# A change to a kernel

A Trainium2 kernel in raw Bass. Each change is traced through the code before it is run; then its result is given, and at the end why.

## The inputs

From the reference program:

~~~python
kernel_name = 'mk_gnn_preln_d4_gnn_r32_7fdc14'
~~~

The reference program's inputs, by name, type and shape:

~~~text
x: float32 [3125, 128]
src: int32 [53125]
dst: int32 [53125]
edge_type_8: int32 [53125]
edge_weight: float32 [53125]
L0_gnn_W1: float32 [128, 128]
L0_gnn_W2: float32 [128, 128]
L0_gnn_a_s: float32 [128]
L0_gnn_a_t: float32 [128]
L1_gnn_weight: float32 [4, 128, 128]
L1_gnn_w_comp: float32 [8, 4]
L1_gnn_root_weight: float32 [128, 128]
L1_gnn_bias: float32 [128]
L2_gnn_W1: float32 [128, 128]
L2_gnn_b1: float32 [128]
L2_gnn_g1: float32 [128]
L2_gnn_be1: float32 [128]
L2_gnn_W2: float32 [128, 128]
L2_gnn_b2: float32 [128]
L2_gnn_g2: float32 [128]
L2_gnn_be2: float32 [128]
L3_gnn_Wq1: float32 [128, 128]
L3_gnn_bq1: float32 [128]
L3_gnn_Wk1: float32 [128, 128]
L3_gnn_bk1: float32 [128]
L3_gnn_Wv1: float32 [128, 128]
L3_gnn_bv1: float32 [128]
L3_gnn_We1: float32 [1, 128]
L3_gnn_Ws1: float32 [128, 128]
L3_gnn_bs1: float32 [128]
L3_gnn_Wq2: float32 [128, 128]
L3_gnn_bq2: float32 [128]
L3_gnn_Wk2: float32 [128, 128]
L3_gnn_bk2: float32 [128]
L3_gnn_Wv2: float32 [128, 128]
L3_gnn_bv2: float32 [128]
L3_gnn_We2: float32 [1, 128]
L3_gnn_Ws2: float32 [128, 128]
L3_gnn_bs2: float32 [128]
~~~

## The kernel

This version passes the check below. Parts that the changes do not touch are left out, as marked.

~~~python
import concourse.bass as bass
from concourse import mybir
from contextlib import ExitStack
class Tally:
    def __init__(self, sem):
        self.sem, self.n, self.at = sem, 0, None
    def enter(self, i, per):
        self.at = (i, per, self.n)
    def leave(self, trips):
        _, per, start = self.at
        self.n, self.at = start + per * trips, None
    def leave_iteration(self):
        assert self.n - self.at[2] == self.at[1], (self.n - self.at[2], self.at[1])
    def step(self, instruction):
        instruction.then_inc(self.sem, 1)
        self.n += 1
        return self.value()
    def value(self):
        return self.n if self.at is None else self.at[0] * self.at[1] + self.n
def gnn_stack_kernel(nc, A, out):
    f32, bf16, i32, u32 = mybir.dt.float32, mybir.dt.bfloat16, mybir.dt.int32, mybir.dt.uint32
    ALU, ACT, AX = mybir.AluOpType, mybir.ActivationFunctionType, mybir.AxisListType
    ds = bass.ds
    N, D = A["x"].shape
    E = A["src"].shape[0]
    P = 128
    TPG, GPC = 4, 8
    TPC = TPG * GPC
    NCH = -(-E // (P * TPC))
    T = NCH * TPC
    EP = T * P
    NB = 2 * -(-(N + P) // (2 * P))
    NP = NB * P
    NPAIR = NB // 2
    NG = NCH * GPC
    FREE = GPC
    ONE = 2
    HEADS, HD = 4, D // 4
    NREL, NBASE = A["L1_gnn_w_comp"].shape
    BIG = 1e30
    EPS = 1e-5
    LASTROWS = N - (N // P) * P
    FULLB = N // P
    assert NCH * TPC * P - E < P and TPC * HEADS == P
    ctx = ExitStack()
    with ctx:
        ctx.enter_context(nc.allow_non_contiguous_dma(reason="columns of a few vectors, and one value for each window"))
        def sb(name, shape, dt=f32):
            return ctx.enter_context(nc.sbuf_tensor(name, shape, dt))
        def sem(name):
            return ctx.enter_context(nc.semaphore(name))
        def dram(name, shape, dt=f32):
            return nc.dram_tensor(name, shape, dt).ap()
        dpad = dram("dst_padded", (EP + 2,), i32)
# ... lines 55 to 64 left out
        numT = sb("sums_transposed", [P, NP])
        extT = sb("extra_sums_transposed", [8, NP])
# ... lines 67 to 79 left out
        bpen = sb("end_penalty_reversed", [P, NCH, P], bf16)
        prefF = sb("start_seen_penalty", [P, NCH, P], bf16)
        prefB = sb("end_ahead_penalty", [P, NCH, P], bf16)
        penF_row = sb("tile_penalty_forward", [1, NCH, HEADS, TPC + 1], bf16)
        penB_row = sb("tile_penalty_backward_reversed", [1, NCH, HEADS, TPC], bf16)
        cont_row = sb("chunk_continues", [1, NCH])
        baseI = sb("window_base", [1, NCH * GPC], i32)
        nbI = sb("shared_node", [1, NCH], i32)
        Sb = sb("edge_node_onehot", [P, GPC, TPG, P])
        prod = sb("query_key_products", [P, 2, TPG * D])
        msg = sb("messages", [P, 2, TPG, D])
        STa = sb("window_distance", [P, 2, TPG * P], bf16)
        ST = sb("node_edge_onehot", [P, 2, TPG * P])
        drow_sb = sb("dst_in_window_row", [P, 2, (GPC // 2) * TPG * P], bf16)
        qwin = sb("query_window", [P, GPC, 132])
        alpha = sb("scores", [P, HEADS, TPC])
        alphax = sb("scan_scores", [P, HEADS, TPC])
        qwe = sb("query_edge_term", [P, HEADS, TPC])
        am = sb("scores_below_max", [P, HEADS, TPC])
        pe8 = sb("edge_factors", [P, 8, TPC])
        Fs = sb("forward_max", [P, P])
        Bs = sb("backward_max", [P, P])
# ... lines 102 to 104 left out
        SF = sb("tile_forward_max", [1, HEADS, TPC + 1])
# ... lines 106 to 142 left out
        ones_f = sb("ones", [P, P])
        headmask = sb("head_mask", [P, HEADS])
        sel_deg = sb("degree_row_selector", [8, P])
        done_mark = sb("done_mark", [1, 1])
        sbrow = sb("tile_backward_row", [1, P])
        wcomp = sb("relation_coefficients", [P, NREL * NBASE])
        blk2 = sb("transposed_block_next", [P, 2, P])
        ring4 = ring[:].rearrange("p (t w) -> p t w", w=2 * D)
        stage = Sb[:].rearrange("p g t j -> p (g t j)")
        stage2 = [stage[:, 0:1024], stage[:, 1024:2048]]
        hdT = vbuf[:, 0:NP]
        dinvT = ring[:, TPC * D:TPC * D + NP]
        W1nat, W2nat, g1nat, g2nat = (prod[:, 0, m * D:(m + 1) * D] for m in range(4))
        basisW = prod[:, 1, :].rearrange("p (b d) -> p b d", d=D)
        wqT = ST[:, 0, 0:2 * P].rearrange("p (q d) -> p q d", d=P)
        iota_i = numblk[:, 0, :].bitcast(i32)
        dst3 = [ring[:, j * NCH * P:(j + 1) * NCH * P].rearrange("q (c p) -> q c p", p=P) for j in range(3)]
        base_col = ring[0:TPC, 3 * NCH * P:3 * NCH * P + NCH]
        penB_in = ring[0:1, 3 * NCH * P + P:3 * NCH * P + P + NCH * P // 2].bitcast(bf16).rearrange("q (c h t) -> q c h t", h=HEADS, t=TPC)
        src_in = vbuf[0:TPC, 0:NCH * P].rearrange("q (c p) -> q c p", p=P)
        type_in = vbuf[0:TPC, NCH * P:2 * NCH * P].rearrange("q (c p) -> q c p", p=P)
        ew_in = numT[0:TPC, 0:NCH * P].rearrange("q (c p) -> q c p", p=P)
        dst_rel = numT[0:TPC, NCH * P:2 * NCH * P].rearrange("q (c p) -> q c p", p=P)
        drow_out = msg[0:TPC].rearrange("p a t d -> p (a t d)").bitcast(bf16)[:, 0:NCH * P].rearrange("q (c p) -> q c p", p=P)
        wx = hT[:].rearrange("p (b d) -> p b d", d=D)
        QX = [ctx.enter_context(nc.psum_tensor(f"QX{i}", [P, TPG, 256], f32)) for i in range(2)]
        NU = [ctx.enter_context(nc.psum_tensor(f"NU{i}", [P, 512], f32)) for i in range(2)]
        MID = ctx.enter_context(nc.psum_tensor("MID", [P, 512], f32))
        MTB = ctx.enter_context(nc.psum_tensor("MTB", [P, 512], f32))
        QXf = [q[:].rearrange("p t w -> p (t w)") for q in QX]
        names = """consts_ready edges_zeroed edges_loaded dst_copied pads_stored dst_loaded x_zeroed x_loaded
            weights_in1 weights_in2 lanes_ready lanesT_ready lanesT_used drow_stored pen_stored pen_loaded idx_ready
            wT_ready wT_used wmul_ready prep_done src_ready
            dve act_own pool_own
            idx_copied slot_taken k_used v_kept rows_used
            drow_in0 drow_in1 st_ready expand_done prod_done qwe_kept
# ... lines 179 to 182 left out
            blk_copied fin_psum fin_used ext_psum ext_used deg_psum deg_sqrt deg_used fin_ready x_ready
            gsum_psum gsum_ready gsq_ready gcn_done h4_row h4_psum h4_block out_stored0 out_stored1 xo_ready
            numT_ready den_ready hT_all deg_ready""".split()
        S = {n: sem(n) for n in names}
        gathered = [sem(f"gathered{g}") for g in range(GPC)]
        qwin_in = [sem(f"qwin_in{g}") for g in range(GPC)]
        NDL = 16 * (3 * HEADS + TPG + 2)
        STORES = [2, 1, 1, 1, 2, 2]
        NWEIGHTS = 6 + 2 * 10 + 4 + 6
        PER = {False: 8, True: 14}
        SBASE = [0, 4 * NG, 5 * NG, NG, 2 * NG, 3 * NG]
        STB = [16 + 16 * NPAIR * sum(STORES[:n + 1]) for n in range(6)]
        block = ctx.enter_context(nc.Block())
        ATT = [dict(k=0, H=1, table=att0_d, width=132, win=q0_d, ww=4, v0=0),
               dict(k=1, H=HEADS, table=kv_d, width=2 * D, win=q_d, ww=132, v0=D),
               dict(k=2, H=HEADS, table=kv_d, width=2 * D, win=q_d, ww=132, v0=D)]
        LIN = [dict(k=0, table=rel_d, idx=relI), dict(k=1, table=gcn_d, idx=srcI), dict(k=2, table=gcn_d, idx=srcI)]
        ORDER = ["att0", "lin0", "lin1", "lin2", "att1", "att2"]
# ... lines 201 to 203 left out
        def _(sp):
# ... lines 205 to 213 left out
            for name, to in (("src", src_in.bitcast(i32)), ("edge_type_8", type_in.bitcast(i32)), ("edge_weight", ew_in)):
# ... lines 215 to 218 left out
                sp.dma_start(to[rows:rows + 1, NCH - 1, 0:E - full - rows * P],
                             A[name][full + rows * P:E].unsqueeze(0)).then_inc(S["edges_loaded"], 16)
            sp.wait_ge(S["dst_copied"], 16)
            sp.wait_ge(S["pads_stored"], 32)
            for j in range(3):
                v = dpad[j:j + EP].rearrange("(c t p) -> t c p", t=TPC, p=P)
                for h in range(HEADS):
                    sp.dma_start(dst3[j].bitcast(i32)[TPC * h:TPC * h + TPC], v).then_inc(S["dst_loaded"], 16)
            bv = dpad[1:EP + 1].rearrange("(c t p) -> t c p", t=TPC, p=P)
            for r in range(TPG):
                sp.dma_start(base_col.bitcast(i32)[r::TPG, :], bv[::TPG, :, 0]).then_inc(S["dst_loaded"], 16)
            sp.dma_start(baseI[:], dpad[1:EP + 1].rearrange("(g q) -> g q", q=TPG * P)[:, 0].unsqueeze(0)).then_inc(S["dst_loaded"], 16)
            sp.dma_start(nbI[:], dpad[0:EP].rearrange("(c q) -> c q", q=TPC * P)[:, 0].unsqueeze(0)).then_inc(S["dst_loaded"], 16)
            sp.wait_ge(S["lanes_ready"], 1)
            sp.dma_start(drow.rearrange("(c t p) -> t c p", t=TPC, p=P), drow_out).then_inc(S["stored0"], 16)
            sp.wait_ge(S["lanes_ready"], 2)
            sp.dma_start(penrow_d[0].rearrange("c t -> t c"), prefF[0:TPC, :, P - 1]).then_inc(S["stored1"], 16)
            sp.dma_start(penrow_d[1].rearrange("c t -> t c"), prefB[0:TPC, :, 0]).then_inc(S["pen_stored"], 16)
# ... lines 237 to 241 left out
            def store_tables(n, parts):
                with sp.Fori(0, NPAIR) as i:
                    for k in range(2):
                        sp.wait_ge(S["staged"], ONE + 2 * NPAIR * n + 2 * i + k + 1)
                        for m, (table, width, off) in enumerate(parts):
                            ins = sp.dma_start(table[ds((2 * i + k) * P, P), :], stage2[k][:, off:off + width])
                            ins.then_inc(S[f"stored{k}"], 16)
            def attention_inputs(a):
                b = att_base(a)
                with sp.Fori(0, NCH) as c:
                    for g in range(GPC):
                        if g % (GPC // 2) == 0:
                            half = g // (GPC // 2)
                            sp.wait_ge(S["st_ready"], ONE + b + GPC * c)
                            sp.dma_start(drow_sb[:, half, :], drow[ds(c * TPC * P + half * TPC * P // 2, TPC * P // 2)]
                                         .unsqueeze(0).broadcast_to([P, TPC * P // 2])).then_inc(S[f"drow_in{half}"], 16)
                        base = sp.value_load(baseI[0:1, ds(c * GPC + g, 1)], min_val=0, max_val=N)
                        sp.wait_ge(S["expand_done"], ONE + b + GPC * c)
                        sp.dma_start(qwin[:, g, 0:a["ww"]], a["win"][ds(base, P), :]).then_inc(qwin_in[g], 16)
            store_tables(0, [(att0_d, 132, 0), (q0_d, 4, 129)])
            sp.wait_ge(S["stored0"], STB[0])
            sp.wait_ge(S["stored1"], STB[0])
            attention_inputs(ATT[0])
            store_tables(1, [(rel_d.rearrange("(n r) d -> n (r d)", r=NREL), NREL * D, 0)])
            store_tables(2, [(gcn_d, D, 0)])
# ... lines 267 to 277 left out
        def _(pool):
# ... lines 279 to 284 left out
            last.then_inc(S["edges_zeroed"], 1)
            pool.iota(iota_i, [[1, P]], base=0, channel_multiplier=0).then_inc(S["consts_ready"], 1)
            pool.iota(iota_pi[:], [[1, 1]], base=0, channel_multiplier=1).then_inc(S["consts_ready"], 1)
            pool.memset(ones_row[:], 1.0)
            pool.memset(eps_t[:], EPS).then_inc(S["consts_ready"], 1)
# ... lines 290 to 299 left out
            pool.memset(delta_ext0[:], 0.0)
            pool.memset(extT[:], 0.0).then_inc(S["consts_ready"], 1)
            def gathers(n, table, width, idx, free, base):
                pool.wait_ge(S["stored0"], STB[n])
                pool.wait_ge(S["stored1"], STB[n])
                rows = ring[:, 0:TPC * width].rearrange("p (t w) -> p t w", w=width)
                HG = GPC // 2
                def copy_indices(c, half, done):
                    if half:
                        pool.wait_ge(S[free[-1]], base[-1] + FREE + GPC * c)
                        pool.sem_inc(S["slot_taken"], 1)
                    elif done is not None:
                        for g in range(HG):
                            pool.wait_ge(gathered[g], 16 * TPG * (n * NCH + done))
                            pool.sem_inc(S["slot_taken"], 1)
                    pool.tensor_copy(idx_slot[:, HG * TPG * half:HG * TPG * (half + 1)],
                                     idx[:, ds(c * TPC + HG * TPG * half, HG * TPG)]).then_inc(S["idx_copied"], 1)
# ... lines 317 to 345 left out
        def _(act):
# ... lines 347 to 349 left out
            act.wait_ge(S["consts_ready"], 1)
            act.dma_start(dpad[0:1].unsqueeze(0), pads_sb[0:1, 0:1]).then_inc(S["pads_stored"], 16)
            act.dma_start(dpad[E + 1:EP + 2].unsqueeze(0), pads_sb[0:1, 1:EP + 2 - E]).then_inc(S["pads_stored"], 16)
            def load(dst, src):
                act.dma_start(dst, src).then_inc(S["weights_in1"], 16)
# ... lines 355 to 374 left out
            SC = HD ** -0.5
# ... lines 376 to 389 left out
            def deviations(m):
                act.wait_ge(S["stats_ready"], m + 1)
                act.activation(rstd[:], mv[:, :, 1], ACT.Sqrt, bias=eps_t[:]).then_inc(S["sqrt_done"], 1)
            def normed_blocks(i, k, m):
                act.wait_ge(S["hT_psum"], ONE + NB * m + 2 * i)
                act.activation(hrow[:, k, :], xN[:, ds(2 * i + k, 1), :].rearrange("p a d -> p (a d)"), ACT.Relu,
                               bias=nbias[:, ds(2 * i + k, 1)], scale=rstd[:, ds(2 * i + k, 1)]).then_inc(S["h_row"], 1)
            def stage_table(i, k, n):
                act.wait_ge(S["tab_psum"], ONE + NB * n + 2 * i + k + 1)
                act.wait_ge(S[f"stored{k}"], (STB[n - 1] if n else 16) + i * (16 * STORES[n]))
                if n == 0:
                    act.copy(stage2[k][:, 0:132], QXf[k][:, 0:132]).then_inc(S["tab_kept"], 1)
                elif n == 1:
                    act.copy(stage2[k][:, 0:NREL * D], QXf[k][:, 0:NREL * D]).then_inc(S["staged"], 1)
                elif n in (2, 3):
                    act.activation(stage2[k][:, 0:D], QXf[k][:, 0:D], ACT.Copy,
                                   scale=dinvN[:, ds(2 * i + k, 1)]).then_inc(S["staged"], 1)
                else:
                    act.copy(stage2[k][:, 0:388], QXf[k][:, 0:388]).then_inc(S["staged"], 1)
            def norm_tables(m, n):
                deviations(m)
                act.wait_ge(S["norm_ready"], m + 1)
                with act.Fori(0, NPAIR) as i:
                    for k in range(2):
                        normed_blocks(i, k, m)
                    for k in range(2):
                        stage_table(i, k, n)
            def attention(a):
# ... lines 418 to 424 left out
                def targets_and_values(c, g):
                    if g % (GPC // 2) == 0:
                        act.wait_ge(S[f"drow_in{g // (GPC // 2)}"], 16 * cb + 16 * (c + 1))
                    q = g % (GPC // 2) * TPG * P
                    act.wait_ge(S["expand_done"], ONE + b + GPC * c + max(g - 1, 0))
                    own.step(act.activation(STa[:, g % 2, :], drow_sb[:, g // (GPC // 2), q:q + TPG * P], ACT.Abs,
                                            bias=neg_iota_p[:]))
# ... lines 432 to 439 left out
                def edge_terms(c, g):
                    act.wait_ge(S["k_used"], (a["k"] - 1) * (NG + FREE) + FREE + GPC * c + g + 1)
                    act.wait_ge(S["alpha_ready"], ONE + cb + c)
                    act.copy(qwe[:, :, TPG * g:TPG * (g + 1)].rearrange("p h t -> p t h"),
                             QX[g % 2][:, :, D:D + HEADS]).then_inc(S["qwe_kept"], 1)
                def front(c):
                    for g in range(GPC):
                        targets_and_values(c, g)
                        if L3 and g:
                            edge_terms(c, g - 1)
                    if L3:
                        edge_terms(c, GPC - 1)
                def exponentials(c):
                    act.wait_ge(S["am_ready"], ONE + cb + c + 1)
                    act.wait_ge(S["nu_ready"], ONE + b + GPC * c)
                    rws = H if L3 else 2
                    act.activation(pe8[:, 0:rws, :], am[:, 0:rws, :], ACT.Exp).then_inc(S["p_ready"], 1)
                    act.wait_ge(S["fac_psum"], cb + c + 1)
                    act.wait_ge(S["rescaled"], ONE + cb + c)
                    act.activation(facs[:, 0:1], MTB[:, P:P + 1], ACT.Exp)
                    ex = 8 if L3 else 3
                    act.activation(facs[0:ex, 1:2], MTB[0:ex, P + 1:P + 2], ACT.Exp).then_inc(S["fac_ready"], 1)
                front(0)
                with act.Fori(0, NCH - 1) as c:
# ... lines 464 to 469 left out
            def copy_blocks(i, k, f, src):
                b = ds((2 * i + k) * P, P)
                act.wait_ge(S["fin_psum"], ONE + NB * f + 2 * i)
                if f in (1, 3, 4):
                    act.copy(blkT[:, k, :], hT[:, b])
                if f in (3, 4):
                    act.copy(extblk[:, k, :], extT[:, b])
                act.copy(numblk[:, k, :], src[:, b]).then_inc(S["blk_copied"], 1)
# ... lines 478 to 495 left out
            def graph_norm(j):
                act.wait_ge(S["numT_ready"], 3 + j)
                act.activation(vbuf[:, 0:N], numT[:, 0:N], ACT.Identity, accum_out=small[:, 0:1]).then_inc(S["gsum_ready"], 1)
                act.wait_ge(S["gsq_ready"], 2 * j + 1)
                act.activation(vbuf[:, 0:N], numT[:, 0:N], ACT.Square, bias=small[:, 2:3], accum_out=small[:, 3:4]
                               ).then_inc(S["gsum_ready"], 1)
                act.wait_ge(S["gsum_psum"], 2 * j + 2)
                act.activation(small[:, 4:5], MTB[:, 1:2], ACT.Sqrt, bias=eps_t[:], scale=1.0 / (N * D)).then_inc(S["sqrt_done"], 1)
                act.wait_ge(S["gsq_ready"], 2 * j + 2)
                act.activation(hT[:], numT[:], ACT.Relu, bias=small[:, 7:8], scale=small[:, 6:7]).then_inc(S["hT_all"], 1)
            graph_norm(0)
            act.wait_ge(S["hT_all"], 1)
# ... lines 508 to 532 left out
        def _(dve):
# ... lines 534 to 536 left out
            def then(ins):
                dve.wait_ge(d.sem, d.step(ins))
            def tt(o, x, y, op):
                return dve.tensor_tensor(o, x, y, op)
# ... lines 541 to 551 left out
            dve.wait_ge(S["edges_loaded"], 16 * 9)
            dve.tensor_copy(src_in, src_in.bitcast(i32)).then_inc(S["src_ready"], 1)
            dve.tensor_copy(type_in, type_in.bitcast(i32)).then_inc(S["src_ready"], 1)
            dve.wait_ge(S["weights_in1"], 16 * NWEIGHTS)
            for q in range(2):
                dve.tensor_scalar(WeH8[q][:, 4:8], headmask[:], wecol[:, q:q + 1], None, ALU.mult).then_inc(S["we_ready"], 1)
            dve.wait_ge(S["dst_loaded"], NDL)
            i3 = [x.bitcast(i32) for x in dst3]
            then(tt(dst_rel, i3[1][0:TPC], base_col.bitcast(i32).unsqueeze(2).broadcast_to([TPC, NCH, P]), ALU.subtract))
# ... lines 561 to 575 left out
            dve.tensor_copy(dstP[:], NU[0][:, 0:T])
            dve.tensor_copy(startP[:], NU[1][:, 0:T]).then_inc(S["idx_ready"], 2)
            dve.memset(numT[:], 0.0).then_inc(S["zeroed"], 1)
            dve.wait_ge(S["pen_loaded"], 16 * 2 * HEADS)
            then(dve.tensor_copy(penB_row[:].rearrange("q c h t -> q (c h) t")[:, :, ::-1],
# ... lines 581 to 584 left out
            def norm_stats(m):
                for b in range(NB):
                    last = dve.bn_stats(stats[:, b, :], xN[:, b, :])
                then(last)
                for b in range(NB):
                    last = dve.bn_aggr(mv[:, b, :], stats[:, b, :])
                last.then_inc(S["stats_ready"], 1)
                dve.wait_ge(S["sqrt_done"], m + 1 + (2 if m == 3 else 0))
                then(dve.reciprocal(rstd[:], rstd[:]))
                dve.scalar_tensor_tensor(nbias[:], mv[:, :, 0], -1.0, rstd[:], ALU.mult, ALU.mult).then_inc(S["norm_ready"], 1)
            def transposed_block(i, k, m, n, to):
                dve.wait_ge(S["hT_psum"], ONE + NB * m + 2 * i + k + 1)
                if n:
                    dve.tensor_copy(hT[:, ds((2 * i + k) * P, P)], NU[k][:, 256:384])
                dve.wait_ge(S["tab_psum"], ONE + NB * n + 2 * i)
                dve.tensor_copy(to[:, k, :], NU[k][:, 256:384]).then_inc(S["hT_block"], 1)
            def norm_tables(m, n):
                norm_stats(m)
                with dve.Fori(0, NPAIR) as i:
                    for k in range(2):
                        transposed_block(i, k, m, n, blkT)
                    if n == 0:
                        for k in range(2):
                            dve.wait_ge(S["tab_kept"], 2 * i + k + 1)
                            dve.tensor_copy(wx[:, ds(2 * i + k, 1), :].rearrange("p a d -> p (a d)"), QXf[k][:, 0:D])
                            tt(stage2[k][:, 132:133], stage2[k][:, 130:131], stage2[k][:, 131:132], ALU.max
                               ).then_inc(S["staged"], 1)
            def attention(a):
                b, cb, H = att_base(a), a["k"] * NCH, a["H"]
                L3 = a["k"] > 0
                LN = P
# ... lines 616 to 627 left out
                def products(c, g):
                    dve.wait_ge(S["expand_done"], ONE + b + GPC * c + g + 1)
                    dve.wait_ge(gathered[g], gb + 16 * TPG * (c + 1))
                    if g >= 2:
                        dve.wait_ge(d.sem, d.value())
                    tt(prod[:, g % 2, :].rearrange("p (t w) -> p t w", w=D), QX[g % 2][:, :, 0:D],
                       rows[:, TPG * g:TPG * g + TPG, 0:D], ALU.mult).then_inc(S["k_used"], 1)
                def head_sums(c, g):
                    dve.wait_ge(S["k_used"], kb + GPC * c + g + 1)
                    d.step(dve.tensor_reduce(
                        alphax[:, :, TPG * g:TPG * g + TPG].rearrange("p h t -> p t h"),
                        prod[:, g % 2, :].rearrange("p (t h d) -> p t h d", t=TPG, h=HEADS), AX.X, ALU.add))
                def at(x, c):
                    return x[:, c, :] if isinstance(c, int) else x[:, ds(c, 1), :].rearrange("p a d -> p (a d)")
                def softmax_factors(c, shared):
                    def onehots(g0, g1):
                        for g in range(g0, g1):
                            tt(Sb[:, g], iota_j[:].unsqueeze(1).broadcast_to([P, TPG, P]),
                               dstP[:, ds(c * TPC + TPG * g, TPG)].unsqueeze(2).broadcast_to([P, TPG, P]),
                               ALU.is_equal).then_inc(S["s_ready"], 1)
                    if L3:
                        dve.wait_ge(S["qwe_kept"], ONE + (a["k"] - 1) * NG + GPC * c + GPC)
                        then(tt(am[:], qwe[:], ewP[:, ds(c * TPC, TPC)].unsqueeze(1).broadcast_to([P, HEADS, TPC]), ALU.mult))
                        tt(alpha[:], am[:], alphax[:], ALU.add).then_inc(S["alpha_ready"], 1)
                        dve.wait_ge(S["alpha_ready"], ONE + cb + c + 1)
                        scan_in = alpha
                    else:
                        dve.wait_ge(S["expand_done"], ONE + b + GPC * c + GPC)
                        dve.wait_ge(S["v_kept"], vb + GPC * c + GPC)
                        qx = QXf[0][:, 0:4 * TPC].rearrange("p (t w) -> p t w", w=4)
# ... lines 658 to 660 left out
                    onehots(0, 2)
                    dve.wait_ge(S["xT_ready"], cb + c + 1)
                    fp = at(fpen, c)
                    bp = at(bpen, c)
# ... lines 665 to 667 left out
                    onehots(2, 4)
                    dve.wait_ge(S["rows_ready"], cb + c + 1)
                    then(dve.tensor_copy(rin[:, :, 1:TPC + 1], MID[0:1, P:P + LN].rearrange("p (h t) -> p h t", h=HEADS)))
                    penF = penF_row[:, ds(c, 1), :, :].rearrange("p a h t -> p (a h t)")
# ... lines 672 to 680 left out
                    onehots(4, 6)
                    dve.wait_ge(S["cols_ready"], cb + c + 1)
                    pf = at(prefF, c)
                    pb = at(prefB, c)
# ... lines 685 to 687 left out
                    onehots(6, 8)
                    dve.wait_ge(S["MT_ready"], cb + c + 1)
                    mt = MTB[:, 0:LN].rearrange("p (h t) -> p h t", h=HEADS)
                    last = tt(am[:, 0:H, :], alpha[:, 0:H, :], mt[:, 0:H, :], ALU.subtract)
# ... lines 692 to 703 left out
                    dve.tensor_copy(rin[:, 0:HEADS, 0:1], SF[:, 0:HEADS, TPC:TPC + 1])
                    dve.wait_ge(S["fac_ready"], cb + c + 1)
                    dve.wait_ge(S["nu_used"], ONE + b + GPC * c)
                    dve.tensor_scalar(numT[:, ds(shared, 1)], numT[:, ds(shared, 1)], facs[:, 0:1], None, ALU.mult)
                    dve.tensor_scalar(extT[0:ex, ds(shared, 1)], extT[0:ex, ds(shared, 1)], facs[0:ex, 1:2], None, ALU.mult
                                      ).then_inc(S["rescaled"], 1)
                    dve.wait_ge(S["p_ready"], cb + c + 1)
                    if L3:
                        tt(pe8[:, HEADS:2 * HEADS, :], pe8[:, 0:HEADS, :],
                           ewP[:, ds(c * TPC, TPC)].unsqueeze(1).broadcast_to([P, HEADS, TPC]), ALU.mult).then_inc(S["factors_ready"], 1)
                    else:
                        tt(pe8[:, 1, :], pe8[:, 1, :], startP[:, ds(c * TPC, TPC)], ALU.mult).then_inc(S["factors_ready"], 1)
                    dve.wait_ge(S["rescaled"], ONE + cb + c + 1)
                def add_sums(c, g, base):
                    dve.wait_ge(S["nu_ready"], ONE + b + GPC * c + g + 1)
                    dve.wait_ge(S["nu_used"], ONE + b + GPC * c + g)
                    w = ds(base[g], P)
                    tt(numT[:, w], numT[:, w], NU[g % 2][:, 0:P], ALU.add)
                    tt(extT[0:ex, w], extT[0:ex, w], NU[g % 2][0:ex, P:2 * P], ALU.add).then_inc(S["nu_used"], 1)
                def messages(c, g):
                    dve.wait_ge(S["v_kept"], vb + GPC * c + g + 1)
                    dve.wait_ge(S["nu_ready"], ONE + b + GPC * c + max(g - 1, 0))
                    v = vals[:, TPG * g:TPG * g + TPG, 0:D].rearrange("p t (h d) -> p t h d", h=H)
                    f = pe8[:, 0:H, TPG * g:TPG * g + TPG].rearrange("p h t -> p t h").unsqueeze(3).broadcast_to([P, TPG, H, D // H])
                    tt(msg[:, g % 2].rearrange("p t (h d) -> p t h d", h=H), v, f, ALU.mult).then_inc(S["msg_ready"], 1)
                def chunk(c, ahead):
                    base = [dve.value_load(baseI[0:1, ds(c * GPC + g, 1)], min_val=0, max_val=N) for g in range(GPC)]
                    shared = dve.value_load(nbI[0:1, ds(c, 1)], min_val=0, max_val=N)
                    softmax_factors(c, shared)
                    for g in range(GPC):
                        messages(c, g)
                        if g:
                            add_sums(c, g - 1, base)
                        if ahead and L3:
                            products(c + 1, g)
                            if g:
                                head_sums(c + 1, g - 1)
                    if ahead and L3:
                        head_sums(c + 1, GPC - 1)
                    add_sums(c, GPC - 1, base)
                if L3:
                    for g in range(GPC):
                        products(0, g)
                        if g:
                            head_sums(0, g - 1)
                    head_sums(0, GPC - 1)
# ... lines 750 to 754 left out
                chunk(NCH - 1, False)
                dve.wait_ge(S["nu_used"], ONE + b + NG)
            def linear(p):
                b = p["k"] * NG
                for k in range(2):
                    dve.wait_ge(S[f"stored{k}"], STB[1 + p["k"]])
                with dve.Fori(0, NCH) as c:
                    base = [dve.value_load(baseI[0:1, ds(c * GPC + g, 1)], min_val=0, max_val=N) for g in range(GPC)]
                    for g in range(GPC):
                        if g == 0:
                            dve.wait_ge(S["rows_used"], p["k"] * (NG + FREE) + FREE + GPC * c)
                        tt(Sb[:, g], iota_j[:].unsqueeze(1).broadcast_to([P, TPG, P]),
                           dstP[:, ds(c * TPC + TPG * g, TPG)].unsqueeze(2).broadcast_to([P, TPG, P]),
                           ALU.is_equal).then_inc(S["s_ready"], 1)
                    for g in range(GPC):
                        dve.wait_ge(S["rows_used"], p["k"] * (NG + FREE) + FREE + GPC * c + g + 1)
                        dve.wait_ge(S["lin_used"], ONE + b + GPC * c + g)
                        w = ds(base[g], P)
                        tt(numT[:, w], numT[:, w], NU[g % 2][:, 0:P], ALU.add).then_inc(S["lin_used"], 1)
                dve.wait_ge(S["lin_used"], ONE + b + NG)
            def extras():
                dve.wait_ge(S["ext_psum"], EXT[0] + 1)
                EXT[0] += 1
                then(dve.tensor_copy(exN[:].rearrange("p b e -> p (b e)"), MID[:, 0:8 * NB]))
            EXT = [0]
            dve.wait_ge(S["x_loaded"], 32)
# ... lines 781 to 818 left out
            with dve.Fori(0, NPAIR) as i:
                for k in range(2):
                    xb = xN[:, ds(2 * i + k, 1), :].rearrange("p a d -> p (a d)")
                    dve.wait_ge(S["fin_psum"], ONE + NB + 2 * i + k + 1)
                    dve.scalar_tensor_tensor(xb, NU[k][:, 0:P], 0.0, xb, ALU.max, ALU.add).then_inc(S["fin_used"], 1)
            dve.wait_ge(S["fin_used"], ONE + 2 * NB)
            then(dve.memset(numT[:], 0.0))
            norm_tables(2, 2)
            def graph_layer(j):
# ... lines 828 to 832 left out
                then(tt(numT[:], numT[:], hdT, ALU.add))
                tt(numT[:], numT[:], dinvT, ALU.mult).then_inc(S["numT_ready"], 1)
                dve.wait_ge(S["gsum_ready"], 2 * j + 1)
                bc, gc, bec = (gcol[:, 3 * j + m:3 * j + m + 1] for m in range(3))
                dve.scalar_tensor_tensor(small[:, 1:2], bc, float(N), small[:, 0:1], ALU.mult, ALU.add
                                         ).then_inc(S["gsum_done"], 1)
                dve.wait_ge(S["gsum_psum"], 2 * j + 1)
                dve.scalar_tensor_tensor(small[:, 2:3], MTB[:, 0:1], -1.0 / (N * D), bc, ALU.mult, ALU.add).then_inc(S["gsq_ready"], 1)
                dve.wait_ge(S["sqrt_done"], 3 + j + 1)
                then(dve.reciprocal(small[:, 5:6], small[:, 4:5]))
# ... lines 843 to 849 left out
            with dve.Fori(0, NPAIR) as i:
                for k in range(2):
                    xb = xN[:, ds(2 * i + k, 1), :].rearrange("p a d -> p (a d)")
                    dve.wait_ge(S["fin_psum"], ONE + 2 * NB + 2 * i + k + 1)
                    tt(xb, NU[k][:, 0:P], xb, ALU.add).then_inc(S["fin_used"], 1)
            dve.wait_ge(S["fin_used"], ONE + 3 * NB)
            then(dve.memset(extT[:], 0.0))
            norm_tables(3, 4)
            for j in range(2):
# ... lines 859 to 863 left out
                with dve.Fori(0, NPAIR) as i:
                    d.enter(i, 2 + 2 * j)
                    for k in range(2):
# ... lines 867 to 871 left out
                        if j == 0:
                            dve.wait_ge(S["hT_psum"], ONE + 4 * NB + 2 * i)
                            tt(hrow[:, k, :], tmpA[:, k, :], NU[k][:, P:2 * P], ALU.add).then_inc(S["h_row"], 1)
                        else:
                            then(tt(tmpA[:, k, :], tmpA[:, k, :], NU[k][:, P:2 * P], ALU.add))
# ... lines 877 to 887 left out
        def _(pe):
            I = ident
            for name in ("expand_done", "nu_ready", "hT_psum", "tab_psum", "fin_psum"):
                pe.sem_inc(S[name], ONE)
            def mm(o, l, r, start=True, stop=True):
                return pe.matmul(o, l, r, start=start, stop=stop)
            pe.wait_ge(S["ident_ready"], 1)
# ... lines 895 to 923 left out
            def transpose_row(i, k, m, n):
                pe.wait_ge(S["h_row"], ONE + NB * m + 2 * i + k + 1)
                pe.wait_ge(S["hT_block"], ONE + NB * n + 2 * i)
                pe.transpose(NU[k][:, 256:384], hrow[:, k, :], I[:]).then_inc(S["hT_psum"], 1)
            def table_block(i, k, n, block):
                pe.wait_ge(S["hT_block"], ONE + NB * n + 2 * i + k + 1)
# ... lines 930 to 943 left out
            def norm_tables(m, n):
                with pe.Fori(0, NPAIR) as i:
                    for k in range(2):
                        transpose_row(i, k, m, n)
                    for k in range(2):
                        table_block(i, k, n, blkT)
            def attention(a):
                b, cb, H = att_base(a), a["k"] * NCH, a["H"]
                L3 = a["k"] > 0
                LN = P
                ex = 8 if L3 else 3
                kb = (a["k"] - 1) * (NG + FREE) + FREE
                sb0 = SBASE[a["k"]]
                def expand(c, g):
                    pe.wait_ge(S["st_ready"], ONE + b + GPC * c + g + 1)
                    pe.wait_ge(qwin_in[g], 16 * cb + 16 * (c + 1))
                    if L3:
                        pe.wait_ge(S["k_used"], kb + GPC * c + max(g - 1, 0))
                        pe.wait_ge(S["qwe_kept"], ONE + (a["k"] - 1) * NG + GPC * c + max(g - 1, 0))
                    elif g == 0:
                        pe.wait_ge(S["am_ready"], ONE + cb + c)
                    for t in range(TPG):
                        to = QX[g % 2][:, t, 0:132] if L3 else QXf[0][:, 4 * (TPG * g + t):4 * (TPG * g + t) + 4]
                        last = mm(to, ST[:, g % 2, t * P:(t + 1) * P], qwin[:, g, 0:a["ww"]])
                    last.then_inc(S["expand_done"], 1)
                def softmax_moves(c):
                    pe.wait_ge(S["alpha_ready"], ONE + cb + c + 1)
                    x = (alpha if L3 else alphax)[:].rearrange("p h t -> p (h t)")
                    pe.transpose(MID[:, 0:P], x, I[:]).then_inc(S["xT_ready"], 1)
                    pe.wait_ge(S["scans_ready"], cb + c + 1)
                    mm(MID[0:1, P:2 * P], Fs[:, P - 1:P], I[:])
                    mm(MID[0:1, 2 * P:3 * P], Bs[:, 0:1], I[:]).then_inc(S["rows_ready"], 1)
                    pe.wait_ge(S["rowscan_ready"], cb + c + 1)
                    mm(MID[:, 384:385], before_row[:], ones_row[:, 0:1])
                    mm(MID[:, 385:386], after_row[:], ones_row[:, 0:1]).then_inc(S["cols_ready"], 1)
                    pe.wait_ge(S["M_ready"], cb + c + 1)
                    pe.transpose(MTB[:, 0:P], Ms[:], I[:]).then_inc(S["MT_ready"], 1)
                    pe.wait_ge(S["delta_ready"], cb + c + 1)
                    mm(MTB[:, P:P + 1], delta_feat[:], ones_row[:, 0:1])
                    mm(MTB[0:ex, P + 1:P + 2], (delta_ext3 if L3 else delta_ext0)[:, 0:ex], ones_row[:, 0:1]
                       ).then_inc(S["fac_psum"], 1)
                    pe.wait_ge(S["factors_ready"], cb + c + 1)
                def window_sums(c, g):
                    pe.wait_ge(S["s_ready"], sb0 + GPC * c + g + 1)
                    pe.wait_ge(S["nu_used"], ONE + b + GPC * c + max(g - 1, 0))
                    for t in range(TPG):
                        mm(NU[g % 2][0:ex, P:2 * P], pe8[:, 0:ex, TPG * g + t], Sb[:, g, t, :], t == 0, t == TPG - 1)
                    pe.wait_ge(S["msg_ready"], ONE + b + GPC * c + g + 1)
                    for t in range(TPG):
                        last = mm(NU[g % 2][:, 0:P], msg[:, g % 2, t, :], Sb[:, g, t, :], t == 0, t == TPG - 1)
                    last.then_inc(S["nu_ready"], 1)
                for g in range(GPC):
                    expand(0, g)
                with pe.Fori(0, NCH - 1) as c:
                    softmax_moves(c)
                    for g in range(GPC):
# ... lines 1000 to 1004 left out
            def linear(p, n):
                b, sb0 = p["k"] * NG, SBASE[3 + p["k"]]
                rows = ring[:, 0:TPC * D].rearrange("p (t w) -> p t w", w=D)
                pe.sem_inc(S["rows_used"], FREE)
                with pe.Fori(0, NCH) as c:
                    for g in range(GPC):
                        pe.wait_ge(gathered[g], n * 16 * TPG * NCH + 16 * TPG * (c + 1))
                        pe.wait_ge(S["s_ready"], sb0 + GPC * c + g + 1)
                        pe.wait_ge(S["lin_used"], ONE + b + GPC * c + max(g - 1, 0))
                        for t in range(TPG):
                            last = mm(NU[g % 2][:, 0:P], rows[:, TPG * g + t, :], Sb[:, g, t, :], t == 0, t == TPG - 1)
                        last.then_inc(S["rows_used"], 1)
            def transposes_of_extras(j):
                pe.wait_ge(S["numT_ready"], (1, 5, 6)[j])
                for b in range(NB):
                    last = pe.transpose(MID[:, 8 * b:8 * b + 8], extT[:, b * P:(b + 1) * P], I[0:8, 0:8])
                last.then_inc(S["ext_psum"], 1)
            def finish_block(i, k, f):
# ... lines 1023 to 1041 left out
            def self_loops(j):
                for q in range(13):
                    if q > 1:
                        pe.wait_ge(S["gcn_pre_used"], 13 * j + q - 1)
                    if q == 0:
                        pe.wait_ge(S["staged"], ONE + NB * (3 + j))
                    mm(QXf[q % 2][:, 0:256], (G1T, G2T)[j][:], hT[:, 256 * q:256 * q + 256]).then_inc(S["gcn_pre_psum"], 1)
            def graph_sums(j):
                pe.wait_ge(S["gsum_done"], j + 1)
                mm(MTB[:, 0:1], ones_f[:], small[:, 1:2]).then_inc(S["gsum_psum"], 1)
                pe.wait_ge(S["gsum_ready"], 2 * j + 2)
                mm(MTB[:, 1:2], ones_f[:], small[:, 3:4]).then_inc(S["gsum_psum"], 1)
            norm_tables(0, 0)
            attention(ATT[0])
# ... lines 1056 to 1059 left out
            for q in range(13):
                pe.wait_ge(S["deg_sqrt"], max(q, 1))
                mm(QXf[q % 2][:, 0:256], sel_deg[:], extT[:, 256 * q:256 * q + 256]).then_inc(S["deg_psum"], 1)
            norm_tables(1, 1)
            linear(LIN[0], 1)
# ... lines 1065 to 1095 left out
def kernel(**inputs):
# ... lines 1097 to 1102 left out
    for name, value in inputs.items():
        a = _np.ascontiguousarray(value)
        arrays[f"in_{name}_dram"] = a
        args[name] = nc.dram_tensor(f"in_{name}_dram", a.shape, _mybir.dt.from_np(a.dtype), kind="ExternalInput").ap()
    out = nc.dram_tensor("out_0_dram", inputs["x"].shape, _mybir.dt.float32, kind="ExternalOutput").ap()
# ... lines 1108 to 1111 left out
~~~

## The check

Each version is built for the chip and then run in the instruction-level simulator with its race detector on. The run must end, and the outputs must be finite and agree with the reference within bounds. A version can fail by a data race, a semaphore race, a deadlock, NaN or inf, wrong values, a read of memory that it has not written, or a refusal by the build. The simulator fills memory that was never written with NaN and refuses most reads of bytes that still belong to an earlier tile.

## Change 1, to the kernel above

~~~diff
--- before.py
+++ after.py
@@ -33,8 +33,9 @@
     NP = NB * P
     NPAIR = NB // 2
     NG = NCH * GPC
+    QS = 2
     FREE = GPC
-    ONE = 2
+    ONE = 8
     HEADS, HD = 4, D // 4
     NREL, NBASE = A["L1_gnn_w_comp"].shape
     BIG = 1e30
@@ -83,7 +84,7 @@
         penF_row = sb("tile_penalty_forward", [1, NCH, HEADS, TPC + 1], bf16)
         penB_row = sb("tile_penalty_backward_reversed", [1, NCH, HEADS, TPC], bf16)
         cont_row = sb("chunk_continues", [1, NCH])
-        baseI = sb("window_base", [1, NCH * GPC], i32)
+        baseI = sb("window_base", [1, NCH * TPC], i32)
         nbI = sb("shared_node", [1, NCH], i32)
         Sb = sb("edge_node_onehot", [P, GPC, TPG, P])
         prod = sb("query_key_products", [P, 2, TPG * D])
@@ -91,7 +92,7 @@
         STa = sb("window_distance", [P, 2, TPG * P], bf16)
         ST = sb("node_edge_onehot", [P, 2, TPG * P])
         drow_sb = sb("dst_in_window_row", [P, 2, (GPC // 2) * TPG * P], bf16)
-        qwin = sb("query_window", [P, GPC, 132])
+        qwin = sb("query_window", [P, QS, TPG, 132])
         alpha = sb("scores", [P, HEADS, TPC])
         alphax = sb("scan_scores", [P, HEADS, TPC])
         qwe = sb("query_edge_term", [P, HEADS, TPC])
@@ -146,13 +147,13 @@
         done_mark = sb("done_mark", [1, 1])
         sbrow = sb("tile_backward_row", [1, P])
         wcomp = sb("relation_coefficients", [P, NREL * NBASE])
-        blk2 = sb("transposed_block_next", [P, 2, P])
         ring4 = ring[:].rearrange("p (t w) -> p t w", w=2 * D)
         stage = Sb[:].rearrange("p g t j -> p (g t j)")
         stage2 = [stage[:, 0:1024], stage[:, 1024:2048]]
         hdT = vbuf[:, 0:NP]
         dinvT = ring[:, TPC * D:TPC * D + NP]
         W1nat, W2nat, g1nat, g2nat = (prod[:, 0, m * D:(m + 1) * D] for m in range(4))
+        blk2 = prod[:, 0, 0:2 * P].rearrange("p (k n) -> p k n", n=P)
         basisW = prod[:, 1, :].rearrange("p (b d) -> p b d", d=D)
         wqT = ST[:, 0, 0:2 * P].rearrange("p (q d) -> p q d", d=P)
         iota_i = numblk[:, 0, :].bitcast(i32)
@@ -169,6 +170,7 @@
         NU = [ctx.enter_context(nc.psum_tensor(f"NU{i}", [P, 512], f32)) for i in range(2)]
         MID = ctx.enter_context(nc.psum_tensor("MID", [P, 512], f32))
         MTB = ctx.enter_context(nc.psum_tensor("MTB", [P, 512], f32))
+        EX = [MID, MTB]
         QXf = [q[:].rearrange("p t w -> p (t w)") for q in QX]
         names = """consts_ready edges_zeroed edges_loaded dst_copied pads_stored dst_loaded x_zeroed x_loaded
             weights_in1 weights_in2 lanes_ready lanesT_ready lanesT_used drow_stored pen_stored pen_loaded idx_ready
@@ -186,10 +188,10 @@
         S = {n: sem(n) for n in names}
         gathered = [sem(f"gathered{g}") for g in range(GPC)]
         qwin_in = [sem(f"qwin_in{g}") for g in range(GPC)]
-        NDL = 16 * (3 * HEADS + TPG + 2)
+        NDL = 16 * (3 * HEADS + 3)
         STORES = [2, 1, 1, 1, 2, 2]
         NWEIGHTS = 6 + 2 * 10 + 4 + 6
-        PER = {False: 8, True: 14}
+        PER = {False: 8 + (TPG - 1) * GPC, True: 14 + (TPG - 1) * GPC}
         SBASE = [0, 4 * NG, 5 * NG, NG, 2 * NG, 3 * NG]
         STB = [16 + 16 * NPAIR * sum(STORES[:n + 1]) for n in range(6)]
         block = ctx.enter_context(nc.Block())
@@ -225,9 +227,8 @@
                 for h in range(HEADS):
                     sp.dma_start(dst3[j].bitcast(i32)[TPC * h:TPC * h + TPC], v).then_inc(S["dst_loaded"], 16)
             bv = dpad[1:EP + 1].rearrange("(c t p) -> t c p", t=TPC, p=P)
-            for r in range(TPG):
-                sp.dma_start(base_col.bitcast(i32)[r::TPG, :], bv[::TPG, :, 0]).then_inc(S["dst_loaded"], 16)
-            sp.dma_start(baseI[:], dpad[1:EP + 1].rearrange("(g q) -> g q", q=TPG * P)[:, 0].unsqueeze(0)).then_inc(S["dst_loaded"], 16)
+            sp.dma_start(base_col.bitcast(i32), bv[:, :, 0]).then_inc(S["dst_loaded"], 16)
+            sp.dma_start(baseI[:], dpad[1:EP + 1].rearrange("(g q) -> g q", q=P)[:, 0].unsqueeze(0)).then_inc(S["dst_loaded"], 16)
             sp.dma_start(nbI[:], dpad[0:EP].rearrange("(c q) -> c q", q=TPC * P)[:, 0].unsqueeze(0)).then_inc(S["dst_loaded"], 16)
             sp.wait_ge(S["lanes_ready"], 1)
             sp.dma_start(drow.rearrange("(c t p) -> t c p", t=TPC, p=P), drow_out).then_inc(S["stored0"], 16)
@@ -255,9 +256,10 @@
                             sp.wait_ge(S["st_ready"], ONE + b + GPC * c)
                             sp.dma_start(drow_sb[:, half, :], drow[ds(c * TPC * P + half * TPC * P // 2, TPC * P // 2)]
                                          .unsqueeze(0).broadcast_to([P, TPC * P // 2])).then_inc(S[f"drow_in{half}"], 16)
-                        base = sp.value_load(baseI[0:1, ds(c * GPC + g, 1)], min_val=0, max_val=N)
-                        sp.wait_ge(S["expand_done"], ONE + b + GPC * c)
-                        sp.dma_start(qwin[:, g, 0:a["ww"]], a["win"][ds(base, P), :]).then_inc(qwin_in[g], 16)
+                        sp.wait_ge(S["expand_done"], ONE + b + GPC * c + g - QS)
+                        for t in range(TPG):
+                            base = sp.value_load(baseI[0:1, ds(c * TPC + TPG * g + t, 1)], min_val=0, max_val=N)
+                            sp.dma_start(qwin[:, g % QS, t, 0:a["ww"]], a["win"][ds(base, P), :]).then_inc(qwin_in[g], 16)
             store_tables(0, [(att0_d, 132, 0), (q0_d, 4, 129)])
             sp.wait_ge(S["stored0"], STB[0])
             sp.wait_ge(S["stored1"], STB[0])
@@ -714,12 +716,17 @@
                     else:
                         tt(pe8[:, 1, :], pe8[:, 1, :], startP[:, ds(c * TPC, TPC)], ALU.mult).then_inc(S["factors_ready"], 1)
                     dve.wait_ge(S["rescaled"], ONE + cb + c + 1)
-                def add_sums(c, g, base):
+                def add_sums(c, g):
                     dve.wait_ge(S["nu_ready"], ONE + b + GPC * c + g + 1)
                     dve.wait_ge(S["nu_used"], ONE + b + GPC * c + g)
-                    w = ds(base[g], P)
-                    tt(numT[:, w], numT[:, w], NU[g % 2][:, 0:P], ALU.add)
-                    tt(extT[0:ex, w], extT[0:ex, w], NU[g % 2][0:ex, P:2 * P], ALU.add).then_inc(S["nu_used"], 1)
+                    for t in range(TPG):
+                        w = ds(dve.value_load(baseI[0:1, ds(c * TPC + TPG * g + t, 1)], min_val=0, max_val=N), P)
+                        u = slice(t * P, (t + 1) * P)
+                        tt(numT[:, w], numT[:, w], NU[g % 2][:, u], ALU.add)
+                        last = tt(extT[0:ex, w], extT[0:ex, w], EX[g % 2][0:ex, u], ALU.add)
+                        if t < TPG - 1:
+                            then(last)
+                    last.then_inc(S["nu_used"], 1)
                 def messages(c, g):
                     dve.wait_ge(S["v_kept"], vb + GPC * c + g + 1)
                     dve.wait_ge(S["nu_ready"], ONE + b + GPC * c + max(g - 1, 0))
@@ -727,20 +734,19 @@
                     f = pe8[:, 0:H, TPG * g:TPG * g + TPG].rearrange("p h t -> p t h").unsqueeze(3).broadcast_to([P, TPG, H, D // H])
                     tt(msg[:, g % 2].rearrange("p t (h d) -> p t h d", h=H), v, f, ALU.mult).then_inc(S["msg_ready"], 1)
                 def chunk(c, ahead):
-                    base = [dve.value_load(baseI[0:1, ds(c * GPC + g, 1)], min_val=0, max_val=N) for g in range(GPC)]
                     shared = dve.value_load(nbI[0:1, ds(c, 1)], min_val=0, max_val=N)
                     softmax_factors(c, shared)
                     for g in range(GPC):
                         messages(c, g)
                         if g:
-                            add_sums(c, g - 1, base)
+                            add_sums(c, g - 1)
                         if ahead and L3:
                             products(c + 1, g)
                             if g:
                                 head_sums(c + 1, g - 1)
                     if ahead and L3:
                         head_sums(c + 1, GPC - 1)
-                    add_sums(c, GPC - 1, base)
+                    add_sums(c, GPC - 1)
                 if L3:
                     for g in range(GPC):
                         products(0, g)
@@ -759,7 +765,7 @@
                 for k in range(2):
                     dve.wait_ge(S[f"stored{k}"], STB[1 + p["k"]])
                 with dve.Fori(0, NCH) as c:
-                    base = [dve.value_load(baseI[0:1, ds(c * GPC + g, 1)], min_val=0, max_val=N) for g in range(GPC)]
+                    d.enter(c, (TPG - 1) * GPC)
                     for g in range(GPC):
                         if g == 0:
                             dve.wait_ge(S["rows_used"], p["k"] * (NG + FREE) + FREE + GPC * c)
@@ -769,8 +775,14 @@
                     for g in range(GPC):
                         dve.wait_ge(S["rows_used"], p["k"] * (NG + FREE) + FREE + GPC * c + g + 1)
                         dve.wait_ge(S["lin_used"], ONE + b + GPC * c + g)
-                        w = ds(base[g], P)
-                        tt(numT[:, w], numT[:, w], NU[g % 2][:, 0:P], ALU.add).then_inc(S["lin_used"], 1)
+                        for t in range(TPG):
+                            w = ds(dve.value_load(baseI[0:1, ds(c * TPC + TPG * g + t, 1)], min_val=0, max_val=N), P)
+                            last = tt(numT[:, w], numT[:, w], NU[g % 2][:, t * P:(t + 1) * P], ALU.add)
+                            if t < TPG - 1:
+                                then(last)
+                        last.then_inc(S["lin_used"], 1)
+                    d.leave_iteration()
+                d.leave(NCH)
                 dve.wait_ge(S["lin_used"], ONE + b + NG)
             def extras():
                 dve.wait_ge(S["ext_psum"], EXT[0] + 1)
@@ -956,7 +968,7 @@
                 sb0 = SBASE[a["k"]]
                 def expand(c, g):
                     pe.wait_ge(S["st_ready"], ONE + b + GPC * c + g + 1)
-                    pe.wait_ge(qwin_in[g], 16 * cb + 16 * (c + 1))
+                    pe.wait_ge(qwin_in[g], 16 * TPG * cb + 16 * TPG * (c + 1))
                     if L3:
                         pe.wait_ge(S["k_used"], kb + GPC * c + max(g - 1, 0))
                         pe.wait_ge(S["qwe_kept"], ONE + (a["k"] - 1) * NG + GPC * c + max(g - 1, 0))
@@ -964,7 +976,7 @@
                         pe.wait_ge(S["am_ready"], ONE + cb + c)
                     for t in range(TPG):
                         to = QX[g % 2][:, t, 0:132] if L3 else QXf[0][:, 4 * (TPG * g + t):4 * (TPG * g + t) + 4]
-                        last = mm(to, ST[:, g % 2, t * P:(t + 1) * P], qwin[:, g, 0:a["ww"]])
+                        last = mm(to, ST[:, g % 2, t * P:(t + 1) * P], qwin[:, g % QS, t, 0:a["ww"]])
                     last.then_inc(S["expand_done"], 1)
                 def softmax_moves(c):
                     pe.wait_ge(S["alpha_ready"], ONE + cb + c + 1)
@@ -987,10 +999,10 @@
                     pe.wait_ge(S["s_ready"], sb0 + GPC * c + g + 1)
                     pe.wait_ge(S["nu_used"], ONE + b + GPC * c + max(g - 1, 0))
                     for t in range(TPG):
-                        mm(NU[g % 2][0:ex, P:2 * P], pe8[:, 0:ex, TPG * g + t], Sb[:, g, t, :], t == 0, t == TPG - 1)
+                        mm(EX[g % 2][0:ex, t * P:(t + 1) * P], pe8[:, 0:ex, TPG * g + t], Sb[:, g, t, :])
                     pe.wait_ge(S["msg_ready"], ONE + b + GPC * c + g + 1)
                     for t in range(TPG):
-                        last = mm(NU[g % 2][:, 0:P], msg[:, g % 2, t, :], Sb[:, g, t, :], t == 0, t == TPG - 1)
+                        last = mm(NU[g % 2][:, t * P:(t + 1) * P], msg[:, g % 2, t, :], Sb[:, g, t, :])
                     last.then_inc(S["nu_ready"], 1)
                 for g in range(GPC):
                     expand(0, g)
@@ -1012,7 +1024,7 @@
                         pe.wait_ge(S["s_ready"], sb0 + GPC * c + g + 1)
                         pe.wait_ge(S["lin_used"], ONE + b + GPC * c + max(g - 1, 0))
                         for t in range(TPG):
-                            last = mm(NU[g % 2][:, 0:P], rows[:, TPG * g + t, :], Sb[:, g, t, :], t == 0, t == TPG - 1)
+                            last = mm(NU[g % 2][:, t * P:(t + 1) * P], rows[:, TPG * g + t, :], Sb[:, g, t, :])
                         last.then_inc(S["rows_used"], 1)
             def transposes_of_extras(j):
                 pe.wait_ge(S["numT_ready"], (1, 5, 6)[j])
~~~

### Trace

**Step 1. The diff, hunk by hunk.**
1. `QS = 2` is new, and `ONE` goes from 2 to 8.
2. `baseI` becomes `[1, NCH * TPC]`, one base per tile.
3. `qwin` goes from `[P, GPC, 132]` to `[P, QS, TPG, 132]`: two slots of four tiles.
4. `blk2` becomes a view of `prod[:, 0, 0:2 * P]`.
5. `EX = [MID, MTB]` names two PSUM banks for the extra sums.
6. `NDL` becomes `16 * (3 * HEADS + 3)`, and `PER` grows by `(TPG - 1) * GPC`.
7. `base_col` is loaded by one DMA. `baseI` is loaded at a stride of `P`.
8. SP's `qwin` loads: four DMAs a group into slot `g % QS`, behind a new `expand_done` bound.
9. DVE's `add_sums` does four pairs of adds, reading `NU` and `EX`. The `chunk` base list goes.
10. DVE's `linear` does four adds a group, with `d.enter` and `d.leave`.
11. PE's `expand` waits `16 * TPG` per chunk on `qwin_in[g]` and reads `qwin[:, g % QS, t, ...]`.
12. PE's `window_sums` and `linear` write separate column blocks per tile, with no accumulation.

**Step 2. `ONE = 8`.** Printed waits and the `pe.sem_inc(S[name], ONE)` line use the name, so the offset moves on both sides. For G = 0 the new SP bound is 8 + 0 - 2 = 6, non-negative. The other increments by `ONE` are not printed. No mismatch is visible.

**Step 3. Startup loads.** Does `NDL` match the issued DMAs? Three values of `j` times four of `h` make 12, then `base_col`, `baseI` and `nbI` make 15. `NDL` is 16 * 15. `dpad[1:EP + 1]` cut in pieces of 128 gives T = NCH * TPC values, the new width of `baseI`. `bv[:, :, 0]` is TPC by NCH, the shape of `base_col`. These agree.

**Step 4. Window bounds.** A base is at most N and a window is 128 wide. `NP` is at least N + P, so the adds stay inside `numT` and `extT`. The index in `baseI` peaks at (NCH - 1) * 32 + 31, its last element.

**Step 5. Space.** `qwin` had 8 * 132 = 1056 floats a partition and now has 2 * 4 * 132 = 1056. `blk2` frees 1024 bytes, and `baseI` adds 24 * NCH words. At NCH = 13 that is 1248 bytes, so the change takes 224 bytes a partition more than before.

**Step 6. `MID` and `MTB` as `EX`.** Can window sums overwrite softmax data still being read? PE waits for `factors_ready` at the end of `softmax_moves`. DVE raises it after waiting on `fac_ready` (ScalarE's reads of `MTB`) and after its own earlier reads of `MID` and `MTB`. For the next chunk, PE waits `alpha_ready`; on the printed L3 path, DVE produces that after the previous chunk's `add_sums`. The ATT0 producer is partly left out.

Within a chunk, `window_sums(c, 2)` reuses `MID` after `nu_used >= ONE + b + GPC * c + 1`, which says `add_sums(c, 0)` finished. Group 3 waits for 2, covering group 1 in `MTB`. The bank is not read and written at once across these pairs.

**Step 7. `start` flags.** Every new matmul has start and stop true. The Trainium skill's "PSUM" page says that such a start clears the written bits of the bank's quadrants, not its data. Nothing accumulates across the four blocks, so the cleared bits do no harm. A block is 128 fp32 columns and four fill one 2 KiB bank exactly.

**Step 8. Overlapping windows in the adds.** Two tiles of a group can share columns of `numT`. Between tiles `then(last)` waits for the `extT` add, which follows the `numT` add on the same strict-FIFO VectorE. Between groups the wait on `nu_used` covers it. In `linear`, `then(last)` and the `lin_used` wait do the same.

**Step 9. Tally counts.** Each `add_sums` steps three times, 24 over eight groups, which equals the addition to both `PER` entries. `linear` enters with 24 and steps 24, so `leave_iteration` is satisfied.

**Step 10. `qwin_in`.** Four DMAs of 16 make 64 per chunk. The wait is 64 * cb + 64 * (c + 1). At c = 0, cb = 0 that is 64, the full count, so no partial completion meets it. The next chunk's increments to the same semaphore come behind `expand_done` of G + 5, after PE has passed its wait.

**Step 11. Reuse of a `qwin` slot.** Let G = b + GPC * c + g. Expansion G ends with `last.then_inc(S["expand_done"], 1)`, leaving ONE + G + 1. Slot `g % 2` was last read by expansion G - 2, whose completion leaves ONE + G - 1. Is that what SP waits for? The line is `sp.wait_ge(S["expand_done"], ONE + b + GPC * c + g - QS)`, which is ONE + G - 2, reached when expansion G - 3 completes.

First trips with b = 0:
- G = 0: bound 6, slot 0, free.
- G = 1: bound 7, slot 1, free.
- G = 2: bound 8, slot 0. PE's opening `sem_inc` alone gives 8, so no expansion need have run.
- G = 3: bound 9, slot 1. Expansion 0 gives 9, but slot 1 is read by expansion 1.
- G = 11 (c = 1, g = 3): bound 17, met by expansion 8; slot 1 is read by expansion 9.
- The last group of a phase has the same shortfall of one.

**Step 12. Does another wait close it?** On SP the only other waits in the loop are the `st_ready` ones at g = 0 and g = 4; none precedes the DMAs of g = 2 after those of g = 0. SP does not wait on `qwin_in`. `value_load` reads `baseI`, which no expansion touches. PE's wait on `qwin_in[0]` orders only group 0's load before expansion 0. The group 2 DMA signals `qwin_in[2]`, which expansion 0 does not wait on.

Thus group 2's DMA to `qwin[:, 0, t, 0:4]` is unordered with expansion 0's reads, and also with group 0's DMA writes to those bytes. The Trainium skill's DMA page states that two DMAs from one queue are not ordered without a completion wait. Nothing closes this suspicion.

**Step 13. Remaining places.** `blk2` now overlaps `W1nat` and `W2nat` and the first `prod` slot; its users are not printed, so nothing is concluded. SP's group 4 `drow` wait is unchanged. The early bound makes SP wait less, so it adds no deadlock.

**Step 14. Forecast.** The off-by-one slot reuse is present in the first attention, on every schedule, since the order is simply missing. Wrong query windows could follow, but the detector should meet the conflicting DMA and PE accesses to `qwin` first. The expected failure is a data race on slot 0 at group 2 of ATT0.

Verdict before the run: it fails with a data race (chance of passing: 4 in 100).

### Result

The version failed with a data race.

~~~text
RaceCondition: Single-core race (core 0)
WRITE(query_window) without proper synchronization with prior op READ(query_window) which is PE instruction #131, but this WRITE is only synchronized with PE instructions through #130. The current op is SDMA packets on HWDGE queue of SP (qSPDynamicHW) engines 0,1,2,3,4,5,6,7,8,9,10,11,12,13,14,15 (#99 on engine 0).
Prior Instruction I-13566 :  PE Matmult wait:S[am_ready]>=8 out=[dt.float32@QX0_set:[[1024, 128], [1, 4]]] in=[dt.float32@query_window_set:[[1056, 128], [1, 4]], dt.float32@node_edge_onehot_set:[[1024, 128], [1, 128]]] start_tensor_calc=True stop_tensor_calc=True tile_size=(128, 128) tile_position=(0, 0) 
Current Instruction I-342 :  SP DMACopy out=[dt.float32@query_window_set:[[1056, 128], [1, 4]], R64[SP_bcreg0_lo:SP_bcreg0_hi]] in=[dt.float32@gat_target_scores_set:R[SP_tmp_340][[4, 128], [1, 4]], R64[SP_bcreg0_lo:SP_bcreg0_hi]] queue=qSPDynamicHW mode=Copy oob_is_err=True cce_op=AluOpType.bypass single_packet=False ant_dge_precooked=True  update:S[qwin_in2]+=16
~~~

## Trying a fix

Step 11 found this. The message's SP DMACopy, updating `qwin_in2`, overwrites slot 0; its order reaches PE instruction #130, whereas the reading Matmult is #131. Bound 8 is PE's initial count. The repair needs one more `expand_done`: 9, from expansion 0.

~~~diff
--- before.py
+++ after.py
@@ -257,5 +257,5 @@
                             sp.dma_start(drow_sb[:, half, :], drow[ds(c * TPC * P + half * TPC * P // 2, TPC * P // 2)]
                                          .unsqueeze(0).broadcast_to([P, TPC * P // 2])).then_inc(S[f"drow_in{half}"], 16)
-                        sp.wait_ge(S["expand_done"], ONE + b + GPC * c + g - QS)
+                        sp.wait_ge(S["expand_done"], ONE + b + GPC * c + g - QS + 1)
                         for t in range(TPG):
                             base = sp.value_load(baseI[0:1, ds(c * TPC + TPG * g + t, 1)], min_val=0, max_val=N)
~~~

The bound becomes ONE + G - 1, exactly what expansion G - 2, the slot's last reader, leaves. That expansion already waited for its own loads, so both reads and earlier DMA writes are covered. Groups 0 and 1 need only 7 and 8, so the start cannot block, and group 4's `drow` load needs only expansion 1. The remaining risk is a hidden fault in left-out users of `blk2`, `MID` or `MTB`; a pass is likely. Chance of passing: 88 in 100.

The patched version passed the check.

The pass bears the bound out and shows that no further fault fails the simulator's check; the patched version was not run on a chip. The patch cures the fault, keeps the two-slot ring and adds no order beyond the slot's last reader. The doubt over `blk2`, `MID` and `MTB` concerned left-out lines.

## Why change 1 failed

A slot may be refilled only after its last reader has finished; this comes from the code and the message. Before the change each group had its own slot, and the bound `ONE + b + GPC * c` covered the previous chunk's reads. The Trainium skill's overview says that engines run in parallel and synchronize only through semaphores, so a chip could multiply by the wrong window (not run).

The trace in hindsight. The cause was reached: step 11's arithmetic decided it, and step 12 found no other ordering. Step 11's printed bounds recount correctly: 6, 7, 8, 9 and 17.

Step 13's "The early bound makes SP wait less" does not hold against the removed wait. That bound was ONE + b + GPC * c; for g = 3 to 7 the changed one is higher by 1 to 5. The patched version, higher still by one, passed, so the check met no deadlock there.

Step 12's second conflict, with group 0's DMA writes, is closed by the same patch: value 9 follows expansion 0, which waits for 64 on `qwin_in[0]`. The pass also settles, for the simulator, the doubts over `blk2` in step 13 and ATT0's `alpha_ready` producer in step 6; both rested on left-out lines.

To carry over. When a buffer with one slot per group shrinks to a ring, write down the semaphore value left by the slot's last reader and compare it with the refill's bound at the first reuse, counting the semaphore's initial offset.
